# A change to a kernel

A Trainium2 kernel in raw Bass. Each change is traced through the code before it is run; then its result is given, and at the end why.

## The reference

~~~python
import numpy as np
import jax
import jax.numpy as jnp
def _softmax(x, axis=-1):
    return jax.nn.softmax(x, axis=axis)
def _gelu(x):
    return jax.nn.gelu(x, approximate=True)
def _silu(x):
    return jax.nn.silu(x)
def _sigmoid(x):
    return jax.nn.sigmoid(x)
def _layernorm(x, axis=-1, eps=1e-05):
    m = jnp.mean(x, axis=axis, keepdims=True)
    v = jnp.var(x, axis=axis, keepdims=True)
    return (x - m) / jnp.sqrt(v + eps)
def _scatter_add(tgt, idx, src, axis=0):
    return tgt.at[idx].add(src)
def _segment_sum(src, seg, n):
    return jax.ops.segment_sum(src, seg, n)
kernel_name = 'mk_cond_resid_d1_seqx_r4_102d6b'
def setup_inputs(seed: int=0):
    np.random.seed(seed)
    _w = jnp.asarray
    def _rec_inputs():
        import jax
        import jax.numpy as jnp
        _rk = jax.random.key(seed)
        x = -7.109e-05 + 0.9999 * jax.random.normal(jax.random.fold_in(_rk, 1), (64, 64, 512), jnp.float32)
        _lenS = 64 - jax.random.randint(jax.random.fold_in(_rk, 7), (64,), 0, max(1, 64 // 4) + 1, jnp.int32)
        _lenS2 = 64 - jax.random.randint(jax.random.fold_in(_rk, 8), (64,), 0, max(1, 64 // 4) + 1, jnp.int32)
        itok_B_1_198 = jax.random.randint(jax.random.fold_in(_rk, 11), (64,), 1, 199, jnp.int32)
        return (x, itok_B_1_198)
    x, itok_B_1_198 = _rec_inputs()
    def _L0_cond_setup():
        import jax, jax.numpy as jnp
        import numpy as np
        B, C, T = (128, 64, 512)
        S, D = (200, 64)
        key = jax.random.key(seed)
        k1, k2, k3 = jax.random.split(key, 3)
        x = jax.random.normal(k1, (B, C, T), dtype=jnp.float32)
        conditions = jax.random.randint(k2, (B,), 0, S, dtype=jnp.int64)
        weights = jax.random.normal(k3, (S, C, D), dtype=jnp.float32) / jnp.sqrt(jnp.float32(C))
        return {'x': x, 'conditions': conditions, 'weights': weights}
    _L0_cond_all = _L0_cond_setup()
    _L0_cond_in = {k: v for k, v in _L0_cond_all.items() if k in ('weights',)}
    del _L0_cond_all
    return {'x': x, 'itok_B_1_198': itok_B_1_198, 'L0_cond_weights': _L0_cond_in['weights']}
def reference(x, itok_B_1_198, L0_cond_weights):
    import jax
    import jax.numpy as jnp
    def _L0_cond_ref(x, conditions, weights):
        import jax, jax.numpy as jnp
        import numpy as np
        B, C, T = (128, 64, 512)
        S, D = (200, 64)
        w = weights[conditions]
        return jnp.einsum('bct,bcd->bdt', x, w)
    x = x + _L0_cond_ref(x, itok_B_1_198, L0_cond_weights)
    return x
_drawn_inputs = setup_inputs
def setup_inputs(seed=0):
    import zlib
    import numpy as np
    out = dict(_drawn_inputs(seed))
    spreads = {}
    factors = {}
    for name, (base, spread) in spreads.items():
        noise = np.random.default_rng([zlib.crc32(name.encode()), seed]).standard_normal(out[name].shape)
        drawn = base * np.exp(spread * noise) if base else spread * noise
        out[name] = jnp.asarray(drawn.astype(out[name].dtype))
    for name, factor in factors.items():
        out[name] = (out[name] * factor).astype(out[name].dtype)
    return out
~~~

## The kernel

This version passes the check below.

~~~python
import concourse.bass as bass
from concourse import mybir
from contextlib import ExitStack
PAIR = 2
def conditioned_residual_kernel(nc: bass.Bass, x: bass.AP, conditions: bass.AP, table: bass.AP, out: bass.AP):
    fp32 = mybir.dt.float32
    i32 = mybir.dt.int32
    ALU = mybir.AluOpType
    P, PAIRS, T = x.shape
    C = D = P // PAIR
    Q = 32
    K = C // Q
    TURNS = PAIRS // 4
    SETS = 2
    LAST = TURNS - 1
    TILED = TURNS // 2
    ctx = ExitStack()
    with ctx:
        def sbuf(name, shape, dtype):
            return ctx.enter_context(nc.sbuf_tensor(name, shape, dtype))
        def semaphore(name):
            return ctx.enter_context(nc.semaphore(name))
        x_sb = sbuf("x_sb", [P, PAIRS, T], fp32)
        y_sb = sbuf("y_sb", [P, PAIRS, T], fp32)
        condition = sbuf("condition", [1, PAIR, Q], i32)
        row_along = sbuf("row_along", [1, PAIR, K, Q], fp32)
        one = sbuf("one", [1, 1], fp32)
        piece = sbuf("piece", [P, K], fp32)
        table_row = sbuf("table_row", [P, 1], i32)
        gathered = sbuf("gathered", [P, D * Q], fp32)
        w_all = sbuf("w_all", [P, D, PAIRS], fp32)
        w_diag = sbuf("w_diag", [P, PAIRS - 4 * TILED, PAIR * D], fp32)
        product = [[ctx.enter_context(nc.psum_tensor(f"product{s}_{h}", [P, 2, T], fp32)) for h in range(PAIR)]
                   for s in range(SETS)]
        x_loaded = [semaphore(f"x_loaded{turn}") for turn in range(TURNS)]
        condition_loaded = semaphore("condition_loaded")
        one_set = semaphore("one_set")
        rows_along = semaphore("rows_along")
        rows_spread = semaphore("rows_spread")
        pieces_set = semaphore("pieces_set")
        rows_known = semaphore("rows_known")
        w_gathered = semaphore("w_gathered")
        identity_added = semaphore("identity_added")
        w_ready = semaphore("w_ready")
        w_zeroed = semaphore("w_zeroed")
        w_placed = semaphore("w_placed")
        multiplied = semaphore("multiplied")
        moved_by_act = semaphore("moved_by_act")
        moved_by_dve = semaphore("moved_by_dve")
        stored = semaphore("stored")
        block = ctx.enter_context(nc.Block())
        def halves(h):
            return slice(h * C, (h + 1) * C)
        def pairs_of(turn):
            return slice(4 * turn, 4 * turn + 4)
        def round_of(turn, j):
            return slice(4 * turn + 2 * j, 4 * turn + 2 * j + 2)
        @block.sync
        def _(sp):
            for turn in range(TURNS):
                sp.dma_start(x_sb[:, pairs_of(turn), :], x[:, pairs_of(turn), :]).then_inc(x_loaded[turn], 16)
            for turn in range(LAST):
                sp.wait_ge(moved_by_act, turn + 1)
                sp.wait_ge(moved_by_dve, turn + 1)
                sp.dma_start(out[:, pairs_of(turn), :], y_sb[:, pairs_of(turn), :]).then_inc(stored, 16)
            for j in range(2):
                sp.wait_ge(moved_by_act, TURNS + j)
                sp.wait_ge(moved_by_dve, TURNS + j)
                sp.dma_start(out[:, round_of(LAST, j), :], y_sb[:, round_of(LAST, j), :]).then_inc(stored, 16)
            sp.wait_ge(stored, 16 * (TURNS + 1))
        @block.scalar
        def _(act):
            act.dma_start(condition[:, :, :], conditions).then_inc(condition_loaded, 16)
            for turn in range(TURNS):
                if turn < TILED:
                    later = slice(4 * turn, 4 * turn + 4)
                    act.wait_ge(w_ready, 1)
                    for h in range(PAIR):
                        nc.scalar.copy(w_diag[halves(h), later, h * D:(h + 1) * D],
                                       w_all[halves(h), :, pairs_of(TILED + turn)].rearrange("p d n -> p n d")
                                       ).then_inc(w_placed, 1)
                if turn < LAST:
                    act.wait_ge(multiplied, turn + 1)
                    nc.scalar.copy(y_sb[:, 4 * turn:4 * turn + 2, :], product[turn % SETS][0][:, :, :]
                                   ).then_inc(moved_by_act, 1)
            for j in range(2):
                act.wait_ge(multiplied, TURNS + j)
                nc.scalar.copy(y_sb[:, 4 * LAST + 2 * j, :], product[LAST % SETS][j][:, 0, :]).then_inc(moved_by_act, 1)
        @block.gpsimd
        def _(pool):
            for q in range(P // Q):
                nc.gpsimd.memset(piece[q * Q:(q + 1) * Q, 0:1], float(1 - q % K)).then_inc(pieces_set, 1)
            pool.wait_ge(pieces_set, 2 * (P // Q))
            nc.gpsimd.memset(w_diag[halves(1), :, 0:D], 0.0).then_inc(w_zeroed, 1)
            pool.wait_ge(rows_known, 1)
            nc.gpsimd.indirect_dma_start(gathered[:, :], None, table,
                                         bass.IndirectOffsetOnAxis(ap=table_row[:, 0:1], axis=0)
                                         ).then_inc(w_gathered, 16)
        @block.tensor
        def _(pe):
            pe.wait_ge(one_set, 1)
            pe.wait_ge(rows_along, K)
            nc.tensor.matmul(product[0][0][:, 0, 0:1], row_along[:, :, :, :].rearrange("one h k n -> one (h k n)"),
                             one[:, :], start=True, stop=True).then_inc(rows_spread, 1)
            pe.wait_ge(w_ready, 1)
            for turn in range(TURNS):
                pe.wait_ge(x_loaded[turn], 16)
                if turn >= SETS:
                    pe.wait_ge(moved_by_act, turn - SETS + 1)
                    pe.wait_ge(moved_by_dve, turn - SETS + 1)
                if turn == TILED:
                    pe.wait_ge(w_zeroed, 2)
                if turn >= TILED:
                    pe.wait_ge(w_placed, PAIR * (turn - TILED + 1))
                for j in range(2):
                    for g in range(2):
                        n = 4 * turn + 2 * j + g
                        if turn >= TILED:
                            product_of = nc.tensor.matmul(product[turn % SETS][j][:, g, :], w_diag[:, n - 4 * TILED, :],
                                                          x_sb[:, n, :], start=True, stop=True)
                            continue
                        for h in range(PAIR):
                            product_of = nc.tensor.matmul(product[turn % SETS][h][halves(g), j, :],
                                                          w_all[halves(h), :, n], x_sb[halves(h), n, :],
                                                          start=True, stop=True)
                    if turn == LAST or j == 1:
                        product_of.then_inc(multiplied, 1)
        @block.vector
        def _(dve):
            nc.vector.memset(w_diag[halves(0), :, D:PAIR * D], 0.0).then_inc(w_zeroed, 1)
            nc.vector.memset(one[:, :], 1.0).then_inc(one_set, 1)
            for q in range(P // Q):
                nc.vector.memset(piece[q * Q:(q + 1) * Q, 1:2], float(q % K)).then_inc(pieces_set, 1)
            dve.wait_ge(condition_loaded, 16)
            for k in range(K):
                nc.vector.tensor_scalar(row_along[:, :, k, :], condition[:, :, :], float(K), float(k), ALU.mult, ALU.add
                                        ).then_inc(rows_along, 1)
            dve.wait_ge(rows_spread, 1)
            nc.vector.tensor_copy(table_row[:, :], product[0][0][:, 0, 0:1]).then_inc(rows_known, 1)
            dve.wait_ge(w_gathered, 16)
            diagonal = bass.AP(gathered, 0, [[D * Q, P], [Q + 1, Q], [Q * Q, K]])
            nc.vector.tensor_tensor(diagonal, diagonal, piece[:, :].unsqueeze(1).to_broadcast([P, Q, K]), ALU.add
                                    ).then_inc(identity_added, 1)
            dve.wait_ge(identity_added, 1)
            nc.vector.transpose(w_all[:, :, :], gathered[:, :].rearrange("p (d c) -> p d c", d=D)
                                ).then_inc(w_ready, 1)
            for turn in range(LAST):
                dve.wait_ge(multiplied, turn + 1)
                nc.vector.tensor_copy(y_sb[:, 4 * turn + 2:4 * turn + 4, :], product[turn % SETS][1][:, :, :]
                                      ).then_inc(moved_by_dve, 1)
            for j in range(2):
                dve.wait_ge(multiplied, TURNS + j)
                nc.vector.tensor_copy(y_sb[:, 4 * LAST + 2 * j + 1, :], product[LAST % SETS][j][:, 1, :]
                                      ).then_inc(moved_by_dve, 1)
def kernel(x, itok_B_1_198, L0_cond_weights):
    import numpy as np
    import concourse.bacc as bacc
    from concourse.bass_utils import run_bass_kernel_spmd
    nc = bacc.Bacc("TRN2", target_bir_lowering=False, num_devices=1)
    B, C, T = x.shape
    S, _, D = L0_cond_weights.shape
    Q = 32
    x_laid = np.asarray(x).reshape(B // PAIR, PAIR, C, T).transpose(1, 2, 0, 3).reshape(PAIR * C, B // PAIR, T)
    table = np.asarray(L0_cond_weights).reshape(S, C // Q, Q, D).transpose(0, 1, 3, 2).reshape(S * (C // Q), D * Q)
    arrays = {"x": np.ascontiguousarray(x_laid),
              "conditions": np.ascontiguousarray(np.asarray(itok_B_1_198).reshape(1, B // PAIR, PAIR).transpose(0, 2, 1)),
              "weights": np.ascontiguousarray(table)}
    args = [nc.dram_tensor(name, a.shape, mybir.dt.from_np(a.dtype), kind="ExternalInput").ap()
            for name, a in arrays.items()]
    out = nc.dram_tensor("out", x_laid.shape, mybir.dt.float32, kind="ExternalOutput").ap()
    conditioned_residual_kernel(nc, *args, out)
    result = run_bass_kernel_spmd(nc, [arrays], core_ids=[0])
    laid = np.asarray(result.results[0]["out"])
    tiled = laid[:, :B // 4].reshape(2, D, B // 16, PAIR, 2, T).transpose(2, 4, 0, 3, 1, 5).reshape(B // 2, D, T)
    whole = laid[:, B // 4:].reshape(PAIR, D, B // 4, T).transpose(2, 0, 1, 3).reshape(B // 2, D, T)
    return np.concatenate([tiled, whole])
~~~

## The check

Each version is built for the chip and then run in the instruction-level simulator with its race detector on. The run must end, and the outputs must be finite and agree with the reference within bounds. A version can fail by a data race, a semaphore race, a deadlock, NaN or inf, wrong values, a read of memory that it has not written, or a refusal by the build. The simulator fills memory that was never written with NaN and refuses most reads of bytes that still belong to an earlier tile.

## Change 1, to the kernel above

~~~diff
--- before.py
+++ after.py
@@ -25,6 +25,7 @@
         condition = sbuf("condition", [1, PAIR, Q], i32)
         row_along = sbuf("row_along", [1, PAIR, K, Q], fp32)
         one = sbuf("one", [1, 1], fp32)
+        zero = sbuf("zero", [P, 1], fp32)
         piece = sbuf("piece", [P, K], fp32)
         table_row = sbuf("table_row", [P, 1], i32)
         gathered = sbuf("gathered", [P, D * Q], fp32)
@@ -35,6 +36,7 @@
         x_loaded = [semaphore(f"x_loaded{turn}") for turn in range(TURNS)]
         condition_loaded = semaphore("condition_loaded")
         one_set = semaphore("one_set")
+        zero_set = semaphore("zero_set")
         rows_along = semaphore("rows_along")
         rows_spread = semaphore("rows_spread")
         pieces_set = semaphore("pieces_set")
@@ -43,7 +45,8 @@
         identity_added = semaphore("identity_added")
         w_ready = semaphore("w_ready")
         w_zeroed = semaphore("w_zeroed")
-        w_placed = semaphore("w_placed")
+        w_placed_by_act = semaphore("w_placed_by_act")
+        w_placed_by_dve = semaphore("w_placed_by_dve")
         multiplied = semaphore("multiplied")
         moved_by_act = semaphore("moved_by_act")
         moved_by_dve = semaphore("moved_by_dve")
@@ -57,7 +60,9 @@
             return slice(4 * turn + 2 * j, 4 * turn + 2 * j + 2)
         @block.sync
         def _(sp):
-            for turn in range(TURNS):
+            for part in (slice(0, P // 8), slice(P // 8, P)):
+                sp.dma_start(x_sb[part, pairs_of(0), :], x[part, pairs_of(0), :]).then_inc(x_loaded[0], 16)
+            for turn in range(1, TURNS):
                 sp.dma_start(x_sb[:, pairs_of(turn), :], x[:, pairs_of(turn), :]).then_inc(x_loaded[turn], 16)
             for turn in range(LAST):
                 sp.wait_ge(moved_by_act, turn + 1)
@@ -71,14 +76,17 @@
         @block.scalar
         def _(act):
             act.dma_start(condition[:, :, :], conditions).then_inc(condition_loaded, 16)
+            act.wait_ge(zero_set, 1)
+            for h in range(PAIR):
+                nc.scalar.copy(w_diag[halves(h), :, (1 - h) * D:(2 - h) * D],
+                               zero[halves(h), :].unsqueeze(2).to_broadcast([C, PAIRS - 4 * TILED, D])
+                               ).then_inc(w_zeroed, 1)
+            act.wait_ge(w_ready, 1)
             for turn in range(TURNS):
                 if turn < TILED:
-                    later = slice(4 * turn, 4 * turn + 4)
-                    act.wait_ge(w_ready, 1)
-                    for h in range(PAIR):
-                        nc.scalar.copy(w_diag[halves(h), later, h * D:(h + 1) * D],
-                                       w_all[halves(h), :, pairs_of(TILED + turn)].rearrange("p d n -> p n d")
-                                       ).then_inc(w_placed, 1)
+                    nc.scalar.copy(w_diag[halves(0), pairs_of(turn), 0:D],
+                                   w_all[halves(0), :, pairs_of(TILED + turn)].rearrange("p d n -> p n d")
+                                   ).then_inc(w_placed_by_act, 1)
                 if turn < LAST:
                     act.wait_ge(multiplied, turn + 1)
                     nc.scalar.copy(y_sb[:, 4 * turn:4 * turn + 2, :], product[turn % SETS][0][:, :, :]
@@ -90,8 +98,6 @@
         def _(pool):
             for q in range(P // Q):
                 nc.gpsimd.memset(piece[q * Q:(q + 1) * Q, 0:1], float(1 - q % K)).then_inc(pieces_set, 1)
-            pool.wait_ge(pieces_set, 2 * (P // Q))
-            nc.gpsimd.memset(w_diag[halves(1), :, 0:D], 0.0).then_inc(w_zeroed, 1)
             pool.wait_ge(rows_known, 1)
             nc.gpsimd.indirect_dma_start(gathered[:, :], None, table,
                                          bass.IndirectOffsetOnAxis(ap=table_row[:, 0:1], axis=0)
@@ -104,14 +110,15 @@
                              one[:, :], start=True, stop=True).then_inc(rows_spread, 1)
             pe.wait_ge(w_ready, 1)
             for turn in range(TURNS):
-                pe.wait_ge(x_loaded[turn], 16)
+                pe.wait_ge(x_loaded[turn], 32 if turn == 0 else 16)
                 if turn >= SETS:
                     pe.wait_ge(moved_by_act, turn - SETS + 1)
                     pe.wait_ge(moved_by_dve, turn - SETS + 1)
                 if turn == TILED:
                     pe.wait_ge(w_zeroed, 2)
                 if turn >= TILED:
-                    pe.wait_ge(w_placed, PAIR * (turn - TILED + 1))
+                    pe.wait_ge(w_placed_by_act, turn - TILED + 1)
+                    pe.wait_ge(w_placed_by_dve, turn - TILED + 1)
                 for j in range(2):
                     for g in range(2):
                         n = 4 * turn + 2 * j + g
@@ -127,7 +134,7 @@
                         product_of.then_inc(multiplied, 1)
         @block.vector
         def _(dve):
-            nc.vector.memset(w_diag[halves(0), :, D:PAIR * D], 0.0).then_inc(w_zeroed, 1)
+            nc.vector.memset(zero[:, :], 0.0).then_inc(zero_set, 1)
             nc.vector.memset(one[:, :], 1.0).then_inc(one_set, 1)
             for q in range(P // Q):
                 nc.vector.memset(piece[q * Q:(q + 1) * Q, 1:2], float(q % K)).then_inc(pieces_set, 1)
@@ -144,7 +151,12 @@
             dve.wait_ge(identity_added, 1)
             nc.vector.transpose(w_all[:, :, :], gathered[:, :].rearrange("p (d c) -> p d c", d=D)
                                 ).then_inc(w_ready, 1)
+            dve.wait_ge(w_ready, 1)
             for turn in range(LAST):
+                if turn < TILED:
+                    nc.vector.tensor_copy(w_diag[halves(1), pairs_of(turn), D:PAIR * D],
+                                          w_all[halves(1), :, pairs_of(TILED + turn)].rearrange("p d n -> p n d")
+                                          ).then_inc(w_placed_by_dve, 1)
                 dve.wait_ge(multiplied, turn + 1)
                 nc.vector.tensor_copy(y_sb[:, 4 * turn + 2:4 * turn + 4, :], product[turn % SETS][1][:, :, :]
                                       ).then_inc(moved_by_dve, 1)
~~~

### Trace

1. The diff, hunk by hunk, with P=128, PAIRS=32, T=512, TURNS=8, LAST=7, TILED=4, K=2, Q=32, C=D=64.
 - New SBUF tensor `zero` [128,1] fp32 and semaphore `zero_set`.
 - `w_placed` becomes `w_placed_by_act` and `w_placed_by_dve`.
 - SP: the turn 0 load of `x_sb` is split into partitions 0:16 and 16:128, both on `x_loaded[0]`.
 - ACT: two broadcast copies zero the off-diagonal blocks of `w_diag`; one `w_ready` wait is hoisted; ACT places only half 0.
 - Pool: the wait on `pieces_set` for 8 and the `w_diag` memset go.
 - PE: waits 32 on `x_loaded[0]`, and waits on both placing semaphores.
 - DVE: its `w_diag` memset becomes a memset of `zero`; it waits on its own `w_ready` and places half 1.

2. Load split. Partitions 0:16 and 16:128 cover all 128 rows without overlap. Each DMA adds 16, and the only wait is `pe.wait_ge(x_loaded[turn], 32 if turn == 0 else 16)`. Does one DMA's early increments mislead it? The total is 32, so the value is met only when both have fully finished. The SP loop then runs turns 1 to 7, each on its own semaphore with a wait for 16. Closed.

3. Zeroing by ACT. For h=0 the destination is `w_diag[0:64, :, 64:128]`; for h=1 it is `w_diag[64:128, :, 0:64]`. The slices have shape [64,16,64]. The source `zero[halves(h), :]` is [64,1], becomes [64,1,1] and broadcasts to [64,16,64], a step-0 SBUF read that starts on partition 0 or 64, the same start as its destination. ACT may read and write SBUF. `zero` is written by `nc.vector.memset(zero[:, :], 0.0).then_inc(zero_set, 1)`, and ACT waits `zero_set` at 1 before reading. PE waits `w_zeroed` at 2, and exactly two increments exist, both on ACT. Closed by `pe.wait_ge(w_zeroed, 2)`.

4. Placing. On trip t in 0..3, ACT writes `w_diag[0:64, 4t:4t+4, 0:64]` from `w_all[0:64, :, 16+4t:20+4t]`. DVE writes `w_diag[64:128, 4t:4t+4, 64:128]` from the upper half of the same pairs. With the two zeroed blocks these are four disjoint quarters. At PE turn 4, n=16..19 uses `w_diag[:, 0..3, :]` with waits of 1 and 1; turn 5 waits 2 and 2; turn 7 waits 4 and 4 and reads indices 12..15. Counts agree with four increments each. The DVE read of its own transposed `w_all` has `dve.wait_ge(w_ready, 1)`, and ACT's has the same wait. Closed.

5. Deadlock. DVE's first memset waits on nothing, so ACT gets `zero_set`. ACT issues the condition load before that wait, so DVE's `condition_loaded` is met. `w_ready` needs gather, `rows_known`, `rows_spread` and `one_set`, none of which needs ACT's later work. PE turns 0 to 3 need no placing; DVE and ACT each place once before waiting for `multiplied`, and PE turn 4 needs only trip 0's placing and the evacuations of turns 0 to 2. In the last turn `multiplied` goes to 8 and 9, against waits of 8 and 9. No cycle.

6. The removed Pool block. The lines gone are `pool.wait_ge(pieces_set, 2 * (P // Q))` and the memset. The memset is replaced in step 3. What else did the wait order? `pieces_set` gets four increments from Pool memsets of `piece[..., 0:1]` and four from DVE memsets of `piece[..., 1:2]`. That was the sole wait on `pieces_set`; after the change nothing waits on it.

7. Who reads `piece`? DVE does: `nc.vector.tensor_tensor(diagonal, diagonal, piece[:, :].unsqueeze(1).to_broadcast([P, Q, K]), ALU.add)`, which reads both columns over 128 partitions. The wait before it is `dve.wait_ge(w_gathered, 16)`. Before the change, Pool had waited for all eight memsets before issuing the gather, so `w_gathered` carried that fact to DVE.

8. Does the remaining chain still carry it for column 0? Pool now runs four memsets, waits `rows_known` at 1, then issues the gather. `rows_known` comes from DVE's `tensor_copy` of `product[0][0]`, whose chain goes back through `rows_spread`, `rows_along`, `one_set` and `condition_loaded`; no Pool memset is on it. The gather follows the memsets only in Pool program order. The Trainium skill's GPSIMD page says that a Pool instruction's completion gates what waits on its semaphore and does not hold back the next Pool instruction, and that the eight cores are not synchronised between instructions. The gather's completion semaphore counts its own data, not the memsets. So the Pool writes of `piece[:, 0:1]` and the DVE read of them are ordered by no semaphore.

9. Could another wait cover it? DVE's waits before the add are `condition_loaded`, `rows_spread` and `w_gathered`. The first is ACT's DMA and the second a matmul fed by DVE. Neither starts from a Pool memset. The suspicion stands for column 0, a cross-engine read after write.

10. Column 1 is DVE to DVE. The memsets precede two `tensor_scalar` operations and a `tensor_copy`; the Trainium skill's VectorE page reports staleness only with no semaphore and no intervening operation between writer and reader. DVE is a strict FIFO, and `rows_along` reaches PE from later DVE operations and returns as `rows_spread`. This is the weaker case, and it is not needed for the finding.

11. Remaining places. The first matmul writes `product[0][0]`, DVE reads it before `rows_known`, and PE turn 0 reuses it after `w_ready`, which follows that read. In the last turn, ACT and DVE read `product[1][j][:, 0, :]` and `[:, 1, :]`, and 512 fp32 fill one bank each, so the banks differ. `zero` adds only four bytes a partition, and the four PSUM tensors still fill eight banks. Nothing else opens.

12. Weighing. In time the memsets very probably finish long before the gather lands, so the values would be right. The ordering by semaphores is nevertheless missing on every schedule, since `pieces_set` is never waited on, and the race detector looks at ordering. The forecast is a data race on `piece` between the Pool memsets of column 0 and the DVE add. The remaining doubt is that Pool program order up to the gather might be credited as completion.

Verdict before the run: it fails with a data race (chance of passing: 12 in 100).

### Result

The version failed with a data race.

~~~text
RaceCondition: Single-core race (core 0)
READ(piece) without proper synchronization with prior op WRITE(piece) which is Pool instruction #5, but this READ is only synchronized with Pool instructions through #4.
Prior Instruction I-120 :  PL Memset out=[dt.float32@piece_set:[[2, 32], [1, 1]]] mode=Const constant=1065353216  update:S[pieces_set]++1
Current Instruction I-225 : DVE TensorTensor wait:S[w_gathered]>=16 out=[dt.float32@gathered_set:[[2048, 128], [33, 32], [1024, 2]]] in=[dt.float32@gathered_set:[[2048, 128], [33, 32], [1024, 2]], dt.float32@piece_set:[[2, 128], [0, 32], [1, 2]]] op=AluOpType.add  update:S[identity_added]++1
~~~

## Trying a fix

Steps 7 and 8 found this: the message's I-225 is the DVE add, waiting only on `w_gathered`, and I-120 is a Pool memset of 1.0 into 32 partitions of `piece`, so `q` is 0 or 2. The reader needs all eight `pieces_set` increments.

~~~diff
--- before.py
+++ after.py
@@ -145,4 +145,5 @@
             dve.wait_ge(rows_spread, 1)
             nc.vector.tensor_copy(table_row[:, :], product[0][0][:, 0, 0:1]).then_inc(rows_known, 1)
+            dve.wait_ge(pieces_set, 2 * (P // Q))
             dve.wait_ge(w_gathered, 16)
             diagonal = bass.AP(gathered, 0, [[D * Q, P], [Q + 1, Q], [Q * Q, K]])
~~~

The wait for 8 on `pieces_set` counts four Pool and four DVE memsets, with no other increment, so both columns of `piece` are complete before the add. None of the eight memsets waits on anything, and the DVE ones come earlier in its own stream, so no cycle arises. The remaining risk is a second fault hidden in the later, unreached parts: PE's use of the blocks zeroed by ACT, or the placing. Steps 3 and 4 count those increments correctly, so it weighs little. Chance of passing: 94 in 100.

The patched version passed the check.

The run confirms that the wait for 8 on `pieces_set` removes the reported race and that no second fault shows in the check; the patched version was not run on a chip. The patch cures the fault and takes back no part of the change. Its count also orders DVE's own memsets of column 1, whose need no run tested alone. The same wait on Pool before the gather would also serve.

## Why change 1 failed

A DMA's completion stands for that DMA's data, and for what its issuing engine had waited on before issuing it, not for compute instructions merely placed ahead of it. The Trainium skill's GPSIMD page agrees: completion gates what waits on the semaphore. Before the change, `pool.wait_ge(pieces_set, 2 * (P // Q))` stood ahead of the gather. The failing version was not run on a chip, so whether the missing order does harm there is open.

The trace in hindsight. Step 8 decided it, on the removal found in step 6 and the reader found in step 7. The failing run settles the doubt of step 12: Pool program order up to the gather is not credited as completion. The passing run of the patched version bears out that steps 2 to 4 and 11 hid no fault that the check sees. It does not settle the column 1 question of step 10, because the wait covers both columns at once.

Step 5 is false in "PE turn 4 needs only trip 0's placing and the evacuations of turns 0 to 2": turn 4 also waits `w_zeroed` at 2 and `x_loaded[4]` at 16. Both are met without a cycle, so its conclusion stands.

To carry over. When a removed block contains a wait, list every increment of that semaphore and every later reader or writer that relied on the wait, directly or through another semaphore; where the wait was for compute instructions, the completion of a later DMA from the same engine does not stand in for it, unless another wait or an explicit drain on that engine, before it issues the DMA, covers those instructions.
